# A change to a kernel

A Trainium2 kernel in raw Bass. Each change is traced through the code before it is run; then its result is given, and at the end why.

## The inputs

The reference program's inputs, by name, type and shape:

~~~text
x: float32 [32, 64, 128]
ctx_1024: float32 [32, 64, 128]
mask_Bx1x1xS2_bk0: bool [32, 1, 1, 64]
L0_xattn_Wq: float32 [128, 128]
L0_xattn_Wk: float32 [128, 128]
L0_xattn_Wv: float32 [128, 128]
L0_xattn_Wo: float32 [128, 128]
L0_ffn_router_w: float32 [16, 128]
L0_ffn_router_bias: float32 [16]
L0_ffn_up_proj: float32 [16, 128, 64]
L0_ffn_gate_proj: float32 [16, 128, 64]
L0_ffn_down_proj: float32 [16, 64, 128]
L0_ffn_sh_gate: float32 [128, 128]
L0_ffn_sh_up: float32 [128, 128]
L0_ffn_sh_down: float32 [128, 128]
~~~

## The kernel

This version passes the check below. Parts that the changes do not touch are left out, as marked.

~~~python
from contextlib import ExitStack
import numpy as np
import concourse.bass as bass
from concourse import mybir
F32 = mybir.dt.float32
F32R = mybir.dt.float32r
U8 = mybir.dt.uint8
U32 = mybir.dt.uint32
ALU = mybir.AluOpType
ACT = mybir.ActivationFunctionType
AX_X = mybir.AxisListType.X
P = 128
BATCHES, S, D = 32, 64, 128
HEADS, DK = 16, 8
TOKENS = BATCHES * S
TILES = TOKENS // P
BPT = P // S
HG = HEADS // 2
HQ = HG // 2
QROWS = HQ * DK
ROWS = BPT * QROWS
PAIRS = HEADS // 2
DV = DK + 1
PW = 32
EXPERTS, E_DIM = 16, 64
EPAIRS = EXPERTS // 2
UNITS = EPAIRS + 1
GT = 4
GROUPS = TILES // GT
GN = GT * P
SPREADS = 4
LN_EPS = 1e-5
W_MOE = 3 * UNITS * P
W_UNIT = 3 * P
W_STEP = W_MOE // TILES
PARTS = (slice(0, GT), slice(GT, 2 * GT), slice(2 * GT, TILES))
SCORE_SCALE = float(DK) ** 0.5
def build_program(nc, x, ctx_nat, ctx_t, mask_row, mask_col, w_att, w_moe, consts, out):
    stack = ExitStack()
    with stack:
        def sb(name, shape, dt=F32):
            return stack.enter_context(nc.sbuf_tensor(name, shape, dt))
        def sem(name):
            return stack.enter_context(nc.semaphore(name))
# ... lines 45 to 52 left out
        wr_sb, bias_row_sb = (w_att_sb[:, 4 * D + i * EXPERTS:4 * D + (i + 1) * EXPERTS] for i in range(2))
# ... lines 54 to 69 left out
        ones_sb = sb("ones_sb", [P, P])
# ... lines 71 to 102 left out
        xt2 = [sb(f"xt2_{p}", [P, P]) for p in range(2)]
        top_v = sb("top_v", [P, TILES, 8])
        top_i = sb("top_i", [P, TILES, 8], U32)
# ... lines 106 to 118 left out
        w_rows = nc.dram_tensor("w_rows", [EXPERTS, TILES, P], F32).ap()
        banks = [stack.enter_context(nc.psum_tensor(f"bank{i}", [P, GN], F32)) for i in range(8)]
# ... lines 121 to 167 left out
        s_att = sem("s_att")
# ... lines 169 to 171 left out
        s_x1 = sem("s_x1")
# ... lines 173 to 178 left out
        s_xt2 = sem("s_xt2")
        s_xt2_hi = sem("s_xt2_hi")
        s_xt2_lo = sem("s_xt2_lo")
        s_w_hi = sem("s_w_hi")
        s_w_lo = sem("s_w_lo")
        s_logit = sem("s_logit")
        s_top_v = sem("s_top_v")
        s_top_i = sem("s_top_i")
# ... lines 187 to 192 left out
        s_ct_sb = sem("s_ct_sb")
# ... lines 194 to 213 left out
        def score_bank(tile, g):
            return score_ps[(2 * tile + g) % 3]
        pt_ps = [banks[7], banks[0]]
        pvt_ps = banks[1][:, 0:2 * P]
        pv_ps = banks[1][:, 2 * P:]
        at_ps, wo_ps, tail_ps = banks[2][:, 0:P], banks[2][:, P:2 * P], banks[4][:, 0:P]
        gate_ps = [banks[5], banks[7]]
        up_ps = [banks[6], banks[0]]
        logit_ps = banks[2][:, 2 * P:2 * P + EXPERTS]
        ct_ps = [banks[4][0:GT * EXPERTS, 2 * P:3 * P], banks[4][0:GT * EXPERTS, 2 * P:3 * P], banks[2][:, 0:P]]
        moe_ps = banks[3]
        yt_ps = banks[4]
        yt_half = [banks[4], banks[1]]
        LEAD = -1
        STEPS = 4
        def peel(step, t):
            step(t, t % 2, lambda lag: 0 <= t - lag < TILES)
        def pipeline(eng, step):
            for t in range(LEAD + 1, TILES):
                step(t, t % 2, lambda lag: 0 <= t - lag < TILES)
        def expert_slots(eng, slot, first):
            for m in range(first, UNITS):
                slot(0, m)
            with eng.Fori(0, GROUPS - 1) as i:
                for m in range(UNITS):
                    slot(i + 1, m)
            for m in range(2):
                slot(GROUPS, m)
        def exists(g, m, back=0):
            n = g * UNITS + m - back if isinstance(g, int) else 0
            return 0 <= n < GROUPS * UNITS
        def back_to_buffer(m):
            return {0: 1, 1: 3}.get(m, 2)
        def last_half(h):
            first = (GROUPS - 1) * GT + h * GT // 2
            return slice(first, first + GT // 2)
        def hid_pieces(g, m):
            last_unit = isinstance(g, int) and (g, m) == (GROUPS, 0)
            return [slice(h * GN // 2, (h + 1) * GN // 2) for h in range(2)] if last_unit else [slice(0, GN)]
        def wait_hid(eng, g, m):
            if m == 0:
                eng.wait_ge(s_hid_u, g * UNITS + 1)
            elif m > 0:
                eng.wait_ge(s_hid, g * EPAIRS + m)
            else:
                eng.wait_ge(s_hid, g * EPAIRS + (m + 1))
        def weigh_experts(part):
            tiles = PARTS[part]
            for k, dst in ((0, comb), (1, comb_b)):
                last = nc.gpsimd.tensor_tensor(dst[:, tiles, :], dst[:, tiles, :],
                                               w_top[:, tiles, k:k + 1].broadcast_to([P, tiles.stop - tiles.start, EXPERTS]),
                                               ALU.mult)
            last.then_inc(s_route[part], 1)
        def join_experts(pool, part):
            tiles = PARTS[part]
            pool.wait_ge(s_route[part], 1)
            nc.gpsimd.tensor_tensor(comb[:, tiles, :], comb[:, tiles, :], comb_b[:, tiles, :], ALU.add)\
                .then_inc(s_comb[part], 1)
        def w_slice(w, u, kind):
            c = (3 * u + kind) * P
            return w[:, c:c + P]
        block = stack.enter_context(nc.Block())
        @block.sync
        def _(sp):
# ... lines 278 to 291 left out
            def store_rows(part):
                sp.wait_ge(s_ct_sb, part + 1)
                sp.dma_start(w_rows[:, PARTS[part], :].rearrange("e t k -> t e k"), comb_t[part][:, :]).then_inc(s_w_rows, 16)
            def spread_weights(n):
                g, pair = divmod(n, EPAIRS)
                if n >= SPREADS:
                    sp.wait_ge(s_hid, n - SPREADS + 1)
                for e in range(2):
                    rows = w_rows[2 * pair + e, g * GT:(g + 1) * GT, :]
                    sp.dma_start(spread[n % SPREADS][e * E_DIM:(e + 1) * E_DIM, :],
                                 rows.rearrange("(o t) k -> o (t k)", o=1).broadcast_to([E_DIM, GN]))\
                        .then_inc(s_spread[n % SPREADS], 16)
            def store_result(n):
                sp.wait_ge(s_y, n + 1)
                tiles = slice(n * GT, (n + 1) * GT) if n < GROUPS - 1 else last_half(n - (GROUPS - 1))
                sp.dma_start(out_view[:, tiles, :], x_sb[:, tiles, :]).then_inc(s_out, 16)
            store_rows(0)
            sp.wait_ge(s_w_rows, 16)
            for n in range(GROUPS * EPAIRS):
                if n == SPREADS:
                    store_rows(1)
                if n == EPAIRS:
                    sp.wait_ge(s_w_rows, 32)
                if n == EPAIRS + SPREADS:
                    store_rows(2)
                    sp.wait_ge(s_w_rows, 48)
                spread_weights(n)
                if n >= EPAIRS and n % EPAIRS == SPREADS + 1:
                    store_result(n // EPAIRS - 1)
            for n in range(GROUPS - 1, GROUPS + 1):
                store_result(n)
            sp.wait_ge(s_out, 16 * (GROUPS + 1))
        @block.gpsimd
        def _(pool):
            nc.gpsimd.memset(ones_sb[:, :], 1.0).then_inc(s_half, 1)
            nc.gpsimd.memset(neg_half[:, :], -0.5).then_inc(s_half, 1)
            nc.gpsimd.memset(eps_sb[:, :], LN_EPS).then_inc(s_half, 1)
            nc.gpsimd.memset(v_all[:, TILES // 2:, :, :, :, :].rearrange("p t b j e d -> p (t b j e d)"), 0.0)\
                .then_inc(s_zero[1], 1)
            pool.wait_ge(s_half, 3)
            def rstd1_of(g):
                p = g % 2
                pool.wait_ge(s_mv1, g + 1)
                nc.gpsimd.tensor_tensor(veps1[p][:, :], mv1[p][:, :, 1], eps_sb[:, :], ALU.add).then_inc(s_veps1, 1)
                pool.wait_ge(s_veps1, g + 1)
                nc.gpsimd.tensor_tensor(rstd1[p][:, :], veps1[p][:, :], neg_half[:, :], ALU.pow).then_inc(s_rstd1, 1)
            def mix_of(g):
                mix = mix_all[:, g * GT:(g + 1) * GT, :]
                blk = mix.rearrange("p t (b s) -> p (t b) s", b=BPT)
                pool.wait_ge(s_mrow, g + 1)
                nc.gpsimd.tensor_tensor(
                    blk, blk,
                    inv_half[:, g * GT * BPT:(g + 1) * GT * BPT].rearrange("p (b o) -> p b o", o=1)
                    .broadcast_to([P, GT * BPT, S]), ALU.mult).then_inc(s_mean, 1)
                pool.wait_ge(s_mean, g + 1)
                nc.gpsimd.tensor_tensor(mix, mix, ident_sb.rearrange("p (o s) -> p o s", o=1).broadcast_to([P, GT, P]),
                                        ALU.add).then_inc(s_mix, 1)
            def q_block(t, p, first):
                if not first:
                    pool.wait_ge(s_score[1], t - 1)
                nc.gpsimd.tensor_tensor(
                    q_blk[p][:, :, :, :],
                    q_all[:, bass.ds(t, 1), :, :].rearrange("p o g (c s) -> p (o g) c s", c=1).broadcast_to([P, 2, BPT, S]),
                    batch_mask_sb.rearrange("p (o b e) -> p o b e", o=1, e=1).broadcast_to([P, 2, BPT, S]), ALU.mult)
            def k_blocks(t, p):
                nc.gpsimd.tensor_tensor(
                    k_blk[p][:, :, :, :],
                    k_all[:, bass.ds(t, 1), :, :].rearrange("p o j (h s) -> p (o j) h s", h=1).broadcast_to([P, 2, HQ, S]),
                    hmask_sb.rearrange("p (o h e) -> p o h e", o=1, e=1).broadcast_to([P, 2, HQ, S]),
                    ALU.mult).then_inc(s_blk, 1)
            rstd1_of(0)
            pool.wait_ge(s_const, 16)
            pool.wait_ge(s_ihalf, 1)
            for g in range(GROUPS):
                mix_of(g)
                if g == GROUPS - 2:
                    pool.wait_ge(s_q_sb, 1)
                    pool.wait_ge(s_k_sb, 1)
                    q_block(0, 0, first=True)
                    k_blocks(0, 0)
                if g + 1 < GROUPS:
                    rstd1_of(g + 1)
            q_block(1, 1, first=True)
            k_blocks(1, 1)
            pool.wait_ge(s_q_sb, GROUPS)
            pool.wait_ge(s_k_sb, GROUPS)
            LOW_WEIGHTS = ((0, 1, 2), (3, 4), (5, 6), (7, 8))
            def low_weights(u):
                cols = slice(u * W_UNIT, (u + 1) * W_UNIT)
                pool.wait_ge(s_w_hi, min(TILES, -(-(u + 1) * W_UNIT // W_STEP)))
                nc.gpsimd.tensor_tensor(w_lo[:, cols], w_moe_sb[:, cols], w_hi[:, cols].bitcast(F32),
                                        ALU.subtract).then_inc(s_w_lo, 1)
            def norm2(t, p):
                pool.wait_ge(s_mv2, t + 1)
                nc.gpsimd.tensor_tensor(veps2[p][:, :], mv2[p][:, 1:2], eps_sb[:, 0:1], ALU.add).then_inc(s_veps2, 1)
                pool.wait_ge(s_veps2, t + 1)
                nc.gpsimd.tensor_tensor(rstd2[p][:, :], veps2[p][:, :], neg_half[:, 0:1], ALU.pow).then_inc(s_rstd2, 1)
                pool.wait_ge(s_rstd2, t + 1)
                nc.gpsimd.tensor_scalar(bias2[p][:, :], mv2[p][:, 0:1], rstd2[p][:, :], -1.0, ALU.mult,
                                        ALU.mult).then_inc(s_bias2, 1)
            def low_tokens(t, p):
                cols = bass.ds(t * P, P)
                pool.wait_ge(s_xt2_hi, t + 1)
                nc.gpsimd.tensor_tensor(xt2_lo[:, cols], xt2[p][:, :], xt2_hi[:, cols].bitcast(F32),
                                        ALU.subtract).then_inc(s_xt2_lo, 1)
            def weigh_part(part):
                pool.wait_ge(s_w_top, part + 1)
                weigh_experts(part)
                join_experts(pool, part)
            def step(t, p, on):
                if on(-2):
                    q_block(t + 2, p, first=False)
                if on(2):
                    norm2(t - 2, p)
                if on(-2):
                    k_blocks(t + 2, p)
                elif t == TILES - 2:
                    for u in range(3):
                        low_weights(u)
                elif t == TILES - 1:
                    for u in range(3, 5):
                        low_weights(u)
                if on(4):
                    low_tokens(t - 4, p)
                if t in (2 * GT + 2, 3 * GT + 2):
                    weigh_part(t // GT - 2)
            pool.wait_ge(s_wmoe, 16)
            pipeline(pool, step)
            norm2(TILES - 2, 0)
            low_tokens(TILES - 4, 0)
            low_weights(5)
            low_weights(6)
            low_tokens(TILES - 3, 1)
            low_weights(7)
            low_weights(8)
            norm2(TILES - 1, 1)
            low_tokens(TILES - 2, 0)
            low_tokens(TILES - 1, 1)
            weigh_part(2)
        @block.scalar
        def _(act):
            act.dma_start(mcol8[:, :], mask_col).then_inc(s_mask_col, 16)
            act.dma_start(mrow8[:, :], mask_row.broadcast_to([P, TOKENS])).then_inc(s_mask_row, 16)
            act.dma_start(w_att_sb[:, :], w_att).then_inc(s_wproj, 16)
            def mask_row_of(g):
                nc.scalar.copy(mix_all[:, g * GT:(g + 1) * GT, :].rearrange("p t k -> p (t k)"),
                               mrow8[:, g * GN:(g + 1) * GN]).then_inc(s_mrow, 1)
            act.wait_ge(s_mask_row, 16)
            mask_row_of(0)
            act.wait_ge(s_vcol, 1)
            def mask_ctx(g):
                act.wait_ge(s_ctx[g % 2], 16 * (g // 2 + 1))
                if g >= 2:
                    act.wait_ge(s_cmix, g - 1)
                for i in range(GT):
                    last = nc.scalar.mul(ctxv_sb[g % 2][:, i, :], ctx_sb[g % 2][:, i, :],
                                         valid_col[:, g * GT + i:g * GT + i + 1])
                last.then_inc(s_ctxv, 1)
            def project(g, p):
                act.wait_ge(s_xt, g + 1)
                nc.scalar.copy(xt_sb[p][:, :], xt_ps[:, :]).then_inc(s_xt_sb, 1)
                if g + 1 < GROUPS:
                    mask_row_of(g + 1)
                act.wait_ge(s_cmix, g + 1)
                nc.scalar.copy(cmix_sb[p][:, :], cmix_ps[:, :]).then_inc(s_cmix_sb, 1)
                if g + 1 < GROUPS:
                    mask_ctx(g + 1)
                else:
                    peel(step, LEAD)
                act.wait_ge(s_q, g + 1)
                nc.scalar.copy(q_all[:, g * GT:(g + 1) * GT, :, :].rearrange("p t g s -> p g t s"),
                               q_ps[:, :].rearrange("p (g t s) -> p g t s", g=2, t=GT)).then_inc(s_q_sb, 1)
                act.wait_ge(s_k, g + 1)
                nc.scalar.copy(k_all[:, g * GT:(g + 1) * GT, :, :].rearrange("p t g s -> p g t s"),
                               k_ps[:, :].rearrange("p (g t s) -> p g t s", g=2, t=GT)).then_inc(s_k_sb, 1)
            mask_ctx(0)
            def high_weights(t):
                cols = bass.ds(t * W_STEP, W_STEP)
                nc.scalar.copy(w_hi[:, cols], w_moe_sb[:, cols]).then_inc(s_w_hi, 1)
            def transposed(t, p, h):
                act.wait_ge(s_pt[h], t + 1)
                nc.scalar.copy(prob_t[p][:, h * GT:(h + 1) * GT, :],
                               pt_ps[h][:, :].rearrange("p (j q) -> p j q", q=P)).then_inc(s_pt_sb[h], 1)
            def exponentials(t, p, g):
                act.wait_ge(s_sub[g], t + 1)
                nc.scalar.activation(prob[p][:, g * GN:(g + 1) * GN], prob[p][:, g * GN:(g + 1) * GN], ACT.Exp,
                                     scale=SCORE_SCALE).then_inc(s_exp[g], 1)
            def attention_to_sbuf(t, p):
                act.wait_ge(s_at, t + 1)
                nc.scalar.copy(att_t[p][:, :], at_ps[:, 0:P]).then_inc(s_at_sb, 1)
            def normalized(t, p):
                act.wait_ge(s_bias2, t + 1)
                nc.scalar.activation(xn2[p][:, :], x_sb[:, bass.ds(t, 1), :].rearrange("p o d -> p (o d)"),
                                     ACT.Identity, scale=rstd2[p][:, :], bias=bias2[p][:, :]).then_inc(s_xn2, 1)
            def values_to_sbuf(t):
                act.wait_ge(s_pvt, t + 1)
                nc.scalar.copy(pvt_sb[:, :], pvt_ps).then_inc(s_pvt_sb, 1)
            def tokens_to_sbuf(t, p):
                act.wait_ge(s_xt2, t + 1)
                cols = bass.ds(t * P, P)
                nc.scalar.copy(xt2[p][:, :], tail_ps[:, 0:P])
                nc.scalar.copy(xt2_hi[:, cols], tail_ps[:, 0:P]).then_inc(s_xt2_hi, 1)
            def step(t, p, on):
                q = 1 - p
                if t in (2 * GT + 1, 3 * GT + 1):
                    tanh_of(t // GT - 2)
                if on(0):
                    transposed(t, p, 0)
                    transposed(t, p, 1)
                if on(1):
                    attention_to_sbuf(t - 1, q)
                if on(2):
                    normalized(t - 2, p)
                if on(-1):
                    exponentials(t + 1, q, 0)
                if on(0):
                    values_to_sbuf(t)
                if on(3):
                    tokens_to_sbuf(t - 3, q)
                if t in (2 * GT + 3,):
                    weights_to_sbuf(0)
                if on(-1):
                    exponentials(t + 1, q, 1)
                if t >= 0:
                    high_weights(t)
            def tanh_of(part):
                tiles = PARTS[part]
                act.wait_ge(s_top_f, tiles.stop // GT)
                nc.scalar.activation(half_tanh[:, tiles], gap[:, tiles], ACT.Tanh, scale=0.5).then_inc(s_tanh, 1)
            for g in range(GROUPS):
                project(g, g % 2)
            def silu(g, m):
                n, r = g * UNITS + m, m % 2
                act.wait_ge(s_gate, n + 1)
                if exists(g, m, back=2):
                    act.wait_ge(s_hid_u, n - back_to_buffer(m) + 1)
                nc.scalar.activation(sig[r][:, :], gate_ps[r][:, :], ACT.Silu).then_inc(s_sig, 1)
            def high_part(g, m):
                n, k = g * UNITS + m, (m - 1) % 3
                wait_hid(act, g, m - 1)
                if exists(g, m, back=4):
                    act.wait_ge(s_down, n - 3)
                for cols in hid_pieces(g, m):
                    nc.scalar.copy(hid_hi[k][:, cols], hid[k][:, cols]).then_inc(s_hid_hi, 1)
            def weights_to_sbuf(part):
                act.wait_ge(s_ct, part + 1)
                nc.scalar.copy(comb_t[part][:, :], ct_ps[part]).then_inc(s_ct_sb, 1)
            def slot(g, m):
                if m == 2 and exists(g, m, back=UNITS):
                    act.wait_ge(s_down, g * UNITS)
                    nc.scalar.copy(moe_t[:, :], moe_ps[:, :]).then_inc(s_moe_sb, 1)
                if exists(g, m):
                    silu(g, m)
                if exists(g, m, back=1):
                    high_part(g, m)
                if isinstance(g, int) and (g, m) == (0, UNITS - 1):
                    weights_to_sbuf(2)
            act.wait_ge(s_wmoe, 16)
            for t in range(LEAD + 1, TILES - 1):
                peel(step, t)
            t, p = TILES - 1, (TILES - 1) % 2
            transposed(t, p, 0)
            transposed(t, p, 1)
            attention_to_sbuf(t - 1, 1 - p)
            silu(0, 0)
            silu(0, 1)
            high_weights(t)
            values_to_sbuf(t)
            high_part(0, 1)
            tokens_to_sbuf(t - 3, 1 - p)
            weights_to_sbuf(1)
            normalized(t - 2, p)
            slot(0, 2)
            normalized(t - 1, 1 - p)
            slot(0, 3)
            attention_to_sbuf(t, p)
            tokens_to_sbuf(t - 2, p)
            slot(0, 4)
            normalized(t, p)
            tokens_to_sbuf(t - 1, 1 - p)
            slot(0, 5)
            tokens_to_sbuf(t, p)
            slot(0, 6)
            tanh_of(2)
            expert_slots(act, slot, 7)
            act.wait_ge(s_down, GROUPS * UNITS)
            for h in range(2):
                cols = slice(h * GN // 2, (h + 1) * GN // 2)
                nc.scalar.copy(moe_t[:, cols], moe_ps[:, cols]).then_inc(s_moe_sb, 1)
        @block.vector
        def _(dve):
            def norm1(g, p):
                dve.wait_ge(s_x[g], 16)
                for i in range(GT):
                    nc.vector.bn_stats(stats1[p][:, i, :], x_sb[:, g * GT + i, :]).then_inc(s_stat1, 1)
                dve.wait_ge(s_stat1, (g + 1) * GT)
                for i in range(GT):
                    last = nc.vector.bn_aggr(mv1[p][:, i, :], stats1[p][:, i, :])
                last.then_inc(s_mv1, 1)
# ... lines 591 to 605 left out
            dve.wait_ge(s_nvalid, 1)
            nc.vector.tensor_scalar(n_valid[:, :], count_ps[:, 0:BATCHES], 0.5, 1.0, ALU.mult, ALU.max).then_inc(s_cnt, 1)
            nc.vector.tensor_scalar(none_valid[:, :], count_ps[:, 0:BATCHES], 0.0, None, ALU.is_equal).then_inc(s_cnt, 1)
            dve.wait_ge(s_cnt, 2)
# ... lines 610 to 625 left out
            def top_two(part):
                tiles = PARTS[part]
                shape = [P, tiles.stop - tiles.start, EXPERTS]
                iota_bc = iota_sb.rearrange("p (o e) -> p o e", o=1).broadcast_to(shape)
                dve.wait_ge(s_top_f, tiles.stop // GT)
                for k, dst in ((0, comb), (1, comb_b)):
                    nc.vector.tensor_tensor(dst[:, tiles, :], iota_bc, top_f[:, tiles, k:k + 1].broadcast_to(shape),
                                            ALU.is_equal)
            def two_weights(part):
                dve.wait_ge(s_tanh, part + 1)
                for k, sign in ((0, -0.5), (1, 0.5)):
                    last = nc.vector.tensor_scalar(w_top[:, PARTS[part], k], half_tanh[:, PARTS[part]], sign, 0.5,
                                                   ALU.mult, ALU.add)
                last.then_inc(s_w_top, 1)
            def residual(t, p):
                x1 = x_sb[:, t, :]
                dve.wait_ge(s_wo, t + 1)
                nc.vector.tensor_tensor(x1, x1, wo_ps[:, 0:D], ALU.add).then_inc(s_x1, 1)
            def moments2(t, p):
                dve.wait_ge(s_x1, t + 1)
                nc.vector.memset(pause[:, 4 + p:5 + p], 0.0)
                nc.vector.bn_stats(stats2[p][:, :], x_sb[:, t, :]).then_inc(s_stat2, 1)
            def mean_and_variance(t, p):
                dve.wait_ge(s_stat2, t + 1)
                nc.vector.memset(pause[:, 6 + p:7 + p], 0.0)
                nc.vector.bn_aggr(mv2[p][:, :], stats2[p][:, :]).then_inc(s_mv2, 1)
            def largest(t):
                dve.wait_ge(s_logit, t + 1)
                nc.vector.max(top_v[:, t, :], logit_ps).then_inc(s_top_v, 1)
            def largest_index(t, p):
                dve.wait_ge(s_top_v, t + 1)
                nc.vector.memset(pause[:, 2 + p:3 + p], 0.0)
                nc.vector.max_index(top_i[:, t, :], top_v[:, t, :], logit_ps).then_inc(s_top_i, 1)
                if t % GT == GT - 1:
                    tiles = slice(t + 1 - GT, t + 1)
                    nc.vector.tensor_tensor(gap[:, tiles], top_v[:, tiles, 1], top_v[:, tiles, 0], ALU.subtract)
                    dve.wait_ge(s_top_i, t + 1)
                    nc.vector.tensor_copy(top_f[:, tiles, :], top_i[:, tiles, 0:2]).then_inc(s_top_f, 1)
            def attention(t, p):
                pv = pv_ps.rearrange("p (j w) -> p j w", w=PW)[:, :, 0:2 * DV].rearrange("p j (e d) -> p j e d", e=2)
                dve.wait_ge(s_pv, t + 1)
                nc.vector.reciprocal(inv_den[p][:, :].rearrange("p (j e) -> p j e", e=2), pv[:, :, :, DK]).then_inc(s_iden, 1)
                dve.wait_ge(s_iden, t + 1)
                nc.vector.tensor_tensor(
                    att[p][:, :, :].rearrange("p (j e) d -> p j e d", e=2), pv[:, :, :, 0:DK],
                    inv_den[p][:, :].rearrange("p (j e o) -> p j e o", e=2, o=1).broadcast_to([P, PAIRS, 2, DK]),
                    ALU.mult).then_inc(s_att, 1)
            def below_maximum(t, p, g):
                score = score_bank(t, g)[:, :].rearrange("p (h s) -> p h s", s=S)
                dve.wait_ge(s_score[g], t + 1)
                nc.vector.tensor_reduce(smax[p][:, g * HG:(g + 1) * HG], score, AX_X, ALU.max).then_inc(s_max[g], 1)
                dve.wait_ge(s_max[g], t + 1)
                nc.vector.tensor_tensor(
                    prob[p][:, g * GN:(g + 1) * GN].rearrange("p (h s) -> p h s", s=S), score,
                    smax[p][:, g * HG:(g + 1) * HG].rearrange("p (h o) -> p h o", o=1).broadcast_to([P, HG, S]),
                    ALU.subtract).then_inc(s_sub[g], 1)
            def step(t, p, on):
                q = 1 - p
                if on(2):
                    residual(t - 2, p)
                if on(5):
                    largest(t - 5)
                if on(2):
                    moments2(t - 2, p)
                if on(5):
                    largest_index(t - 5, q)
                if on(2):
                    mean_and_variance(t - 2, p)
                if on(1):
                    attention(t - 1, q)
                if on(-1):
                    below_maximum(t + 1, q, 0)
                    below_maximum(t + 1, q, 1)
                if t in (2 * GT, 3 * GT):
                    top_two(t // GT - 2)
                if t in (2 * GT + 1, 3 * GT + 1):
                    two_weights(t // GT - 2)
# ... lines 703 to 721 left out
            def result(g):
                rows = x_sb[:, bass.ds(g * GT, GT), :]
                dve.wait_ge(s_yt, g + 1)
                nc.vector.tensor_tensor(rows, yt_ps[:, :].rearrange("p (t d) -> p t d", d=D), rows,
                                        ALU.add).then_inc(s_y, 1)
            def product(g, m):
                n, r = g * UNITS + m, m % 2
                dve.wait_ge(s_sig, n + 1)
                dve.wait_ge(s_up, n + 1)
                dst = hid_u[r] if m > 0 else hid[m % 3]
                nc.vector.tensor_tensor(dst[:, :], sig[r][:, :], up_ps[r][:, :], ALU.mult).then_inc(s_hid_u, 1)
            def low_part(g, m):
                n, k = g * UNITS + m, (m - 1) % 3
                if exists(g, m, back=4):
                    dve.wait_ge(s_down, n - 3)
                for h, cols in enumerate(hid_pieces(g, m)):
                    dve.wait_ge(s_hid_hi, n + h)
                    nc.vector.tensor_tensor(hid_lo[k][:, cols], hid[k][:, cols], hid_hi[k][:, cols].bitcast(F32),
                                            ALU.subtract).then_inc(s_hid_lo, 1)
            def weighted(g, m):
                n, r = g * UNITS + m, m % 2
                dve.wait_ge(s_hid_u, n + 1)
                k, turns = (m - 1) % SPREADS, EPAIRS // SPREADS
                dve.wait_ge(s_spread[k], (g * turns + (m - 1) // SPREADS + 1) * 32)
                nc.vector.tensor_tensor(hid[m % 3][:, :], hid_u[r][:, :], spread[k], ALU.mult).then_inc(s_hid, 1)
            def slot(g, m):
                if exists(g, m):
                    product(g, m)
                if exists(g, m, back=1):
                    low_part(g, m)
                if exists(g, m) and m > 0:
                    weighted(g, m)
                if m == 3 and exists(g, m, back=UNITS):
                    result(g - 1)
            pipeline(dve, step)
            t, p = TILES - 1, (TILES - 1) % 2
            product(0, 0)
            residual(t - 1, 1 - p)
            largest(t - 4)
            moments2(t - 1, 1 - p)
            largest_index(t - 4, p)
            mean_and_variance(t - 1, 1 - p)
            product(0, 1)
            low_part(0, 1)
            weighted(0, 1)
            attention(t, p)
            slot(0, 2)
            largest(t - 3)
            largest_index(t - 3, 1 - p)
            slot(0, 3)
            residual(t, p)
            largest(t - 2)
            moments2(t, p)
            largest_index(t - 2, p)
            mean_and_variance(t, p)
            slot(0, 4)
            largest(t - 1)
            largest_index(t - 1, 1 - p)
            slot(0, 5)
            largest(t)
            largest_index(t, p)
            slot(0, 6)
            top_two(2)
            two_weights(2)
            expert_slots(dve, slot, 7)
            for h in range(2):
                rows = x_sb[:, last_half(h), :]
                dve.wait_ge(s_yt, GROUPS + h)
                nc.vector.tensor_tensor(rows, yt_half[h][:, 0:GN // 2].rearrange("p (t d) -> p t d", d=D), rows,
                                        ALU.add).then_inc(s_y, 1)
        @block.tensor
        def _(pe):
            def keep_busy(products):
                for _ in range(products):
                    nc.tensor.matmul(score_ps[0][:, 0:P], ones_sb[:, :], ones_sb[:, :], start=True, stop=True)
# ... lines 797 to 799 left out
            nc.tensor.matmul(count_ps[:, 0:BATCHES], ones_sb[:, :], valid_key[:, :], start=True,
                             stop=True).then_inc(s_nvalid, 1)
            keep_busy(5)
            pe.wait_ge(s_const, 16)
            def project(g, p, first=False):
                if first:
                    pe.wait_ge(s_wproj, 16)
# ... lines 807 to 827 left out
                for w, src, have, dst, drained, made in ((wq_sb, xt_sb, s_xt_sb, q_ps, s_q_sb, s_q),
# ... lines 829 to 840 left out
                    last.then_inc(made, 1)
            def values_as_rows(t):
                pe.wait_ge(s_pvt_sb, t + 1)
                for g in range(2):
                    last = nc.tensor.transpose(pv_ps[:, g * P:(g + 1) * P], pvt_sb[:, g * P:(g + 1) * P], ident_sb)
                last.then_inc(s_pv, 1)
            def attention_transposed(t, p):
                pe.wait_ge(s_att, t + 1)
                if t > 0:
                    pe.wait_ge(s_x1, t)
                nc.tensor.transpose(at_ps, att[p][:, :, :].rearrange("p h d -> p (h d)"), ident_sb).then_inc(s_at, 1)
            def output_projection(t, p):
                pe.wait_ge(s_at_sb, t + 1)
                nc.tensor.matmul(wo_ps, att_t[p][:, :], wo_sb, start=True, stop=True).then_inc(s_wo, 1)
            def norm_transposed(t, p):
                pe.wait_ge(s_xn2, t + 1)
                if t > 0:
                    pe.wait_ge(s_xt2_hi, t)
                nc.tensor.transpose(tail_ps, xn2[p][:, :], ident_sb).then_inc(s_xt2, 1)
            def router(t, p, summed):
                pe.wait_ge(s_xt2_hi, t + 1)
                pe.wait_ge(s_x1, summed)
                if t > 0:
                    pe.wait_ge(s_top_i, t)
                nc.tensor.matmul(logit_ps, ones_sb[:, :], bias_row_sb, start=True, stop=False)
                nc.tensor.matmul(logit_ps, xt2[p][:, :], wr_sb, start=False, stop=True).then_inc(s_logit, 1)
            def transposes(t, p, h):
                pe.wait_ge(s_exp[h], t + 1)
                for j in range(GT):
                    c = (h * GT + j) * P
                    last = nc.tensor.transpose(pt_ps[h][:, j * P:(j + 1) * P], prob[p][:, c:c + P], ident_sb)
                last.then_inc(s_pt[h], 1)
            def values(t, p):
                for h in range(2):
                    pe.wait_ge(s_pt_sb[h], t + 1)
                    for c in range(GT):
                        j = h * GT + c
                        for b in range(BPT):
                            last = nc.tensor.matmul(
                                pvt_ps[c * PW:c * PW + 2 * DV, h * P + b * S:h * P + (b + 1) * S],
                                v_all[:, t, b, j, :, :].rearrange("p e d -> p (e d)"),
                                prob_t[p][:, j, b * S:(b + 1) * S], start=True, stop=True, tile_position=(0, c * PW))
                last.then_inc(s_pvt, 1)
# ... lines 884 to 896 left out
            def step(t, p, on):
                q = 1 - p
                pe.wait_ge(s_blk, t + 2)
                if t == 0:
                    pe.wait_ge(s_q_sb, GROUPS)
                scores(t + 1, q)
                if on(1):
                    if t == 1:
                        pe.wait_ge(s_v_sb, GROUPS)
                    values_as_rows(t - 1)
                if on(0):
                    transposes(t, p, 0)
                    transposes(t, p, 1)
                if on(4):
                    router(t - 4, p, t - 1)
                if t == 2 * GT + 3:
                    weights_as_rows(0)
                if on(3):
                    norm_transposed(t - 3, q)
                if on(1):
                    attention_transposed(t - 1, q)
                if on(0):
                    if t == 0:
                        pe.wait_ge(s_vden, 2)
                    if t % GT == 0:
                        pe.wait_ge(s_v_sb, t // GT + 1)
                    values(t, p)
                if on(1):
                    output_projection(t - 1, q)
                if t == 2 * GT + 3:
                    pe.wait_ge(s_ct_sb, 1)
            for g in range(GROUPS):
                if g == GROUPS - 1:
                    peel(step, LEAD)
                project(g, g % 2, first=g == 0)
            def three_products(out, w_parts, moving_parts, start, stop):
                (wh, wl), (mh, ml) = w_parts, moving_parts
                for k, (w, moving) in enumerate(((wh, mh), (wh, ml), (wl, mh))):
                    last = nc.tensor.matmul(out, w, moving, start=start and k == 0, stop=stop and k == 2)
                return last
            def sums_as_rows():
                for k in range(GT):
                    last = nc.tensor.transpose(yt_ps[:, k * P:(k + 1) * P], moe_t[:, k * P:(k + 1) * P], ident_sb)
                last.then_inc(s_yt, 1)
            def weights_as_rows(part):
                pe.wait_ge(s_comb[part], 1)
                if part == 2:
                    pe.wait_ge(s_x1, TILES)
                nc.tensor.transpose(ct_ps[part], comb[:, PARTS[part], :].rearrange("p t e -> p (t e)"),
                                    ident_sb).then_inc(s_ct, 1)
            def gate(g, m):
                n, r = g * UNITS + m, m % 2
                if m == 0:
                    pe.wait_ge(s_xt2_lo, g * GT + GT)
                if isinstance(g, int):
                    pe.wait_ge(s_w_lo, m + 1)
                if exists(g, m, back=2):
                    pe.wait_ge(s_sig, n - back_to_buffer(m) + 1)
                three_products(gate_ps[r][:, :], (w_slice(w_hi, m, 0), w_slice(w_lo, m, 0)), x_parts(g),
                               True, True).then_inc(s_gate, 1)
            def up(g, m):
                n, r = g * UNITS + m, m % 2
                if exists(g, m, back=2):
                    pe.wait_ge(s_hid_u, n - back_to_buffer(m) + 1)
                three_products(up_ps[r][:, :], (w_slice(w_hi, m, 1), w_slice(w_lo, m, 1)), x_parts(g),
                               True, True).then_inc(s_up, 1)
            def x_parts(g):
                return xt2_hi[:, bass.ds(g * GN, GN)], xt2_lo[:, bass.ds(g * GN, GN)]
            def slot(g, m):
                if exists(g, m):
                    gate(g, m)
                    up(g, m)
                down(g, m)
                if isinstance(g, int) and (g, m) == (0, UNITS - 1):
                    pe.wait_ge(s_top_i, TILES)
                    weights_as_rows(2)
            def down(g, m):
                n = g * UNITS + m
                if exists(g, m, back=2):
                    u = (m - 2) % UNITS
                    if u == 0 and exists(g, m, back=UNITS):
                        pe.wait_ge(s_moe_sb, g)
                    for h, cols in enumerate(hid_pieces(g, m - 1)):
                        pe.wait_ge(s_hid_lo, n - 1 + h)
                        last = three_products(moe_ps[:, cols], (w_slice(w_hi, u, 2), w_slice(w_lo, u, 2)),
                                              (hid_hi[u % 3][:, cols], hid_lo[u % 3][:, cols]), u == 0,
                                              u == UNITS - 1 and cols.stop == GN)
                    last.then_inc(s_down, 1)
                    if u == 0 and exists(g, m, back=UNITS):
                        sums_as_rows()
            for t in range(LEAD + 1, TILES - 1):
                peel(step, t)
            t, p = TILES - 1, (TILES - 1) % 2
            pe.wait_ge(s_sub[0], TILES)
            gate(0, 0)
            transposes(t, p, 0)
            values_as_rows(t - 1)
            pe.wait_ge(s_sub[1], TILES)
            up(0, 0)
            router(t - 4, p, t - 1)
            transposes(t, p, 1)
            weights_as_rows(1)
            norm_transposed(t - 3, 1 - p)
            attention_transposed(t - 1, 1 - p)
            pe.wait_ge(s_pt_sb[0], TILES)
            gate(0, 1)
            values(t, p)
            up(0, 1)
            output_projection(t - 1, 1 - p)
            gate(0, 2)
            up(0, 2)
            values_as_rows(t)
            down(0, 2)
            gate(0, 3)
            router(t - 3, 1 - p, t)
            up(0, 3)
            pe.wait_ge(s_ct_sb, 2)
            norm_transposed(t - 2, p)
            pe.wait_ge(s_top_i, t - 2)
            attention_transposed(t, p)
            down(0, 3)
            gate(0, 4)
            router(t - 2, p, t)
            output_projection(t, p)
            up(0, 4)
            norm_transposed(t - 1, 1 - p)
            down(0, 4)
            gate(0, 5)
            router(t - 1, 1 - p, TILES)
            up(0, 5)
            norm_transposed(t, p)
            down(0, 5)
            gate(0, 6)
            router(t, p, TILES)
            up(0, 6)
            down(0, 6)
            expert_slots(pe, slot, 7)
            for h in range(2):
                pe.wait_ge(s_moe_sb, GROUPS + h)
                for k in range(GT // 2):
                    c = (h * GT // 2 + k) * P
                    last = nc.tensor.transpose(yt_half[h][:, k * P:(k + 1) * P], moe_t[:, c:c + P], ident_sb)
                last.then_inc(s_yt, 1)
def host_layout(inputs):
# ... lines 1041 to 1045 left out
    def pairs(w):
        return w.transpose(1, 0, 2).reshape(D, EPAIRS, P)
    gate = np.concatenate([a["L0_ffn_sh_gate"].T[:, None, :], pairs(a["L0_ffn_gate_proj"])], axis=1)
    up = np.concatenate([a["L0_ffn_sh_up"].T[:, None, :], pairs(a["L0_ffn_up_proj"])], axis=1)
    down = np.concatenate([a["L0_ffn_sh_down"].T[:, None, :],
                           a["L0_ffn_down_proj"].reshape(EPAIRS, P, D).transpose(1, 0, 2)], axis=1)
# ... lines 1052 to 1060 left out
    iota = np.tile(np.arange(EXPERTS, dtype=np.float32), (P, 1))
# ... lines 1062 to 1068 left out
def kernel(**inputs):
# ... lines 1070 to 1073 left out
    args = {n: nc.dram_tensor(n, a.shape, mybir.dt.from_np(a.dtype), kind="ExternalInput").ap()
            for n, a in arrays.items()}
    out = nc.dram_tensor("out", (TOKENS, D), F32, kind="ExternalOutput").ap()
# ... lines 1077 to 1080 left out
~~~

## The check

Each version is built for the chip and then run in the instruction-level simulator with its race detector on. The run must end, and the outputs must be finite and agree with the reference within bounds. A version can fail by a data race, a semaphore race, a deadlock, NaN or inf, wrong values, a read of memory that it has not written, or a refusal by the build. The simulator fills memory that was never written with NaN and refuses most reads of bytes that still belong to an earlier tile.

## Change 1, to the kernel above

~~~diff
--- before.py
+++ after.py
@@ -220,6 +220,7 @@
         gate_ps = [banks[5], banks[7]]
         up_ps = [banks[6], banks[0]]
         logit_ps = banks[2][:, 2 * P:2 * P + EXPERTS]
+        last_logit_ps = banks[1][:, 0:EXPERTS]
         ct_ps = [banks[4][0:GT * EXPERTS, 2 * P:3 * P], banks[4][0:GT * EXPERTS, 2 * P:3 * P], banks[2][:, 0:P]]
         moe_ps = banks[3]
         yt_ps = banks[4]
@@ -232,11 +233,11 @@
             for t in range(LEAD + 1, TILES):
                 step(t, t % 2, lambda lag: 0 <= t - lag < TILES)
         def expert_slots(eng, slot, first):
-            for m in range(first, UNITS):
-                slot(0, m)
-            with eng.Fori(0, GROUPS - 1) as i:
+            for n in range(first, 2 * UNITS):
+                slot(n // UNITS, n % UNITS)
+            with eng.Fori(0, GROUPS - 2) as i:
                 for m in range(UNITS):
-                    slot(i + 1, m)
+                    slot(i + 2, m)
             for m in range(2):
                 slot(GROUPS, m)
         def exists(g, m, back=0):
@@ -312,8 +313,9 @@
                     store_rows(1)
                 if n == EPAIRS:
                     sp.wait_ge(s_w_rows, 32)
-                if n == EPAIRS + SPREADS:
+                if n == 2 * EPAIRS - 2:
                     store_rows(2)
+                if n == 2 * EPAIRS:
                     sp.wait_ge(s_w_rows, 48)
                 spread_weights(n)
                 if n >= EPAIRS and n % EPAIRS == SPREADS + 1:
@@ -375,10 +377,9 @@
             k_blocks(1, 1)
             pool.wait_ge(s_q_sb, GROUPS)
             pool.wait_ge(s_k_sb, GROUPS)
-            LOW_WEIGHTS = ((0, 1, 2), (3, 4), (5, 6), (7, 8))
-            def low_weights(u):
-                cols = slice(u * W_UNIT, (u + 1) * W_UNIT)
-                pool.wait_ge(s_w_hi, min(TILES, -(-(u + 1) * W_UNIT // W_STEP)))
+            def low_weights(t):
+                cols = slice(t * W_STEP, (t + 1) * W_STEP)
+                pool.wait_ge(s_w_hi, t + 1)
                 nc.gpsimd.tensor_tensor(w_lo[:, cols], w_moe_sb[:, cols], w_hi[:, cols].bitcast(F32),
                                         ALU.subtract).then_inc(s_w_lo, 1)
             def norm2(t, p):
@@ -401,16 +402,12 @@
             def step(t, p, on):
                 if on(-2):
                     q_block(t + 2, p, first=False)
+                if on(1):
+                    low_weights(t - 1)
                 if on(2):
                     norm2(t - 2, p)
                 if on(-2):
                     k_blocks(t + 2, p)
-                elif t == TILES - 2:
-                    for u in range(3):
-                        low_weights(u)
-                elif t == TILES - 1:
-                    for u in range(3, 5):
-                        low_weights(u)
                 if on(4):
                     low_tokens(t - 4, p)
                 if t in (2 * GT + 2, 3 * GT + 2):
@@ -419,13 +416,10 @@
             pipeline(pool, step)
             norm2(TILES - 2, 0)
             low_tokens(TILES - 4, 0)
-            low_weights(5)
-            low_weights(6)
+            low_weights(TILES - 1)
             low_tokens(TILES - 3, 1)
-            low_weights(7)
-            low_weights(8)
+            low_tokens(TILES - 2, 0)
             norm2(TILES - 1, 1)
-            low_tokens(TILES - 2, 0)
             low_tokens(TILES - 1, 1)
             weigh_part(2)
         @block.scalar
@@ -544,7 +538,9 @@
                     silu(g, m)
                 if exists(g, m, back=1):
                     high_part(g, m)
-                if isinstance(g, int) and (g, m) == (0, UNITS - 1):
+                if isinstance(g, int) and (g, m) == (1, 0):
+                    tanh_of(2)
+                if isinstance(g, int) and (g, m) == (1, 2):
                     weights_to_sbuf(2)
             act.wait_ge(s_wmoe, 16)
             for t in range(LEAD + 1, TILES - 1):
@@ -554,25 +550,24 @@
             transposed(t, p, 1)
             attention_to_sbuf(t - 1, 1 - p)
             silu(0, 0)
+            values_to_sbuf(t)
             silu(0, 1)
             high_weights(t)
-            values_to_sbuf(t)
             high_part(0, 1)
             tokens_to_sbuf(t - 3, 1 - p)
             weights_to_sbuf(1)
+            slot(0, 2)
             normalized(t - 2, p)
-            slot(0, 2)
-            normalized(t - 1, 1 - p)
             slot(0, 3)
             attention_to_sbuf(t, p)
             tokens_to_sbuf(t - 2, p)
+            normalized(t - 1, 1 - p)
             slot(0, 4)
-            normalized(t, p)
             tokens_to_sbuf(t - 1, 1 - p)
             slot(0, 5)
+            normalized(t, p)
+            slot(0, 6)
             tokens_to_sbuf(t, p)
-            slot(0, 6)
-            tanh_of(2)
             expert_slots(act, slot, 7)
             act.wait_ge(s_down, GROUPS * UNITS)
             for h in range(2):
@@ -649,13 +644,15 @@
                 dve.wait_ge(s_stat2, t + 1)
                 nc.vector.memset(pause[:, 6 + p:7 + p], 0.0)
                 nc.vector.bn_aggr(mv2[p][:, :], stats2[p][:, :]).then_inc(s_mv2, 1)
+            def logits_of(t):
+                return logit_ps if t < TILES - GT else last_logit_ps
             def largest(t):
                 dve.wait_ge(s_logit, t + 1)
-                nc.vector.max(top_v[:, t, :], logit_ps).then_inc(s_top_v, 1)
+                nc.vector.max(top_v[:, t, :], logits_of(t)).then_inc(s_top_v, 1)
             def largest_index(t, p):
                 dve.wait_ge(s_top_v, t + 1)
                 nc.vector.memset(pause[:, 2 + p:3 + p], 0.0)
-                nc.vector.max_index(top_i[:, t, :], top_v[:, t, :], logit_ps).then_inc(s_top_i, 1)
+                nc.vector.max_index(top_i[:, t, :], top_v[:, t, :], logits_of(t)).then_inc(s_top_i, 1)
                 if t % GT == GT - 1:
                     tiles = slice(t + 1 - GT, t + 1)
                     nc.vector.tensor_tensor(gap[:, tiles], top_v[:, tiles, 1], top_v[:, tiles, 0], ALU.subtract)
@@ -757,33 +754,36 @@
             t, p = TILES - 1, (TILES - 1) % 2
             product(0, 0)
             residual(t - 1, 1 - p)
-            largest(t - 4)
             moments2(t - 1, 1 - p)
-            largest_index(t - 4, p)
             mean_and_variance(t - 1, 1 - p)
             product(0, 1)
             low_part(0, 1)
             weighted(0, 1)
+            largest(t - 4)
+            largest_index(t - 4, p)
             attention(t, p)
             slot(0, 2)
+            slot(0, 3)
             largest(t - 3)
             largest_index(t - 3, 1 - p)
-            slot(0, 3)
+            slot(0, 4)
             residual(t, p)
             largest(t - 2)
             moments2(t, p)
             largest_index(t - 2, p)
             mean_and_variance(t, p)
-            slot(0, 4)
+            slot(0, 5)
             largest(t - 1)
             largest_index(t - 1, 1 - p)
-            slot(0, 5)
+            slot(0, 6)
+            slot(0, 7)
             largest(t)
             largest_index(t, p)
-            slot(0, 6)
+            slot(0, 8)
+            slot(1, 0)
             top_two(2)
             two_weights(2)
-            expert_slots(dve, slot, 7)
+            expert_slots(dve, slot, UNITS + 1)
             for h in range(2):
                 rows = x_sb[:, last_half(h), :]
                 dve.wait_ge(s_yt, GROUPS + h)
@@ -846,6 +846,8 @@
                 last.then_inc(s_pv, 1)
             def attention_transposed(t, p):
                 pe.wait_ge(s_att, t + 1)
+                if t >= TILES - 2:
+                    pe.wait_ge(s_top_i, t - 3)
                 if t > 0:
                     pe.wait_ge(s_x1, t)
                 nc.tensor.transpose(at_ps, att[p][:, :, :].rearrange("p h d -> p (h d)"), ident_sb).then_inc(s_at, 1)
@@ -857,13 +859,20 @@
                 if t > 0:
                     pe.wait_ge(s_xt2_hi, t)
                 nc.tensor.transpose(tail_ps, xn2[p][:, :], ident_sb).then_inc(s_xt2, 1)
-            def router(t, p, summed):
+            def logits(out, t, p):
+                nc.tensor.matmul(out, ones_sb[:, :], bias_row_sb, start=True, stop=False)
+                nc.tensor.matmul(out, xt2[p][:, :], wr_sb, start=False, stop=True).then_inc(s_logit, 1)
+            def router(t, p):
                 pe.wait_ge(s_xt2_hi, t + 1)
-                pe.wait_ge(s_x1, summed)
+                pe.wait_ge(s_x1, t + 3 if t < TILES - GT - 1 else TILES - 1)
                 if t > 0:
                     pe.wait_ge(s_top_i, t)
-                nc.tensor.matmul(logit_ps, ones_sb[:, :], bias_row_sb, start=True, stop=False)
-                nc.tensor.matmul(logit_ps, xt2[p][:, :], wr_sb, start=False, stop=True).then_inc(s_logit, 1)
+                logits(logit_ps, t, p)
+            def last_router(t, p):
+                pe.wait_ge(s_xt2_hi, t + 1)
+                pe.wait_ge(s_att, TILES)
+                pe.wait_ge(s_top_i, t)
+                logits(last_logit_ps, t, p)
             def transposes(t, p, h):
                 pe.wait_ge(s_exp[h], t + 1)
                 for j in range(GT):
@@ -908,9 +917,11 @@
                     transposes(t, p, 0)
                     transposes(t, p, 1)
                 if on(4):
-                    router(t - 4, p, t - 1)
+                    router(t - 4, p)
                 if t == 2 * GT + 3:
                     weights_as_rows(0)
+                if t == 2 * GT + 4:
+                    pe.wait_ge(s_ct_sb, 1)
                 if on(3):
                     norm_transposed(t - 3, q)
                 if on(1):
@@ -923,8 +934,6 @@
                     values(t, p)
                 if on(1):
                     output_projection(t - 1, q)
-                if t == 2 * GT + 3:
-                    pe.wait_ge(s_ct_sb, 1)
             for g in range(GROUPS):
                 if g == GROUPS - 1:
                     peel(step, LEAD)
@@ -948,8 +957,8 @@
                 n, r = g * UNITS + m, m % 2
                 if m == 0:
                     pe.wait_ge(s_xt2_lo, g * GT + GT)
-                if isinstance(g, int):
-                    pe.wait_ge(s_w_lo, m + 1)
+                if isinstance(g, int) and g == 0:
+                    pe.wait_ge(s_w_lo, -(-(m + 1) * W_UNIT // W_STEP))
                 if exists(g, m, back=2):
                     pe.wait_ge(s_sig, n - back_to_buffer(m) + 1)
                 three_products(gate_ps[r][:, :], (w_slice(w_hi, m, 0), w_slice(w_lo, m, 0)), x_parts(g),
@@ -967,8 +976,7 @@
                     gate(g, m)
                     up(g, m)
                 down(g, m)
-                if isinstance(g, int) and (g, m) == (0, UNITS - 1):
-                    pe.wait_ge(s_top_i, TILES)
+                if isinstance(g, int) and (g, m) == (1, 2):
                     weights_as_rows(2)
             def down(g, m):
                 n = g * UNITS + m
@@ -991,46 +999,48 @@
             gate(0, 0)
             transposes(t, p, 0)
             values_as_rows(t - 1)
+            transposes(t, p, 1)
             pe.wait_ge(s_sub[1], TILES)
             up(0, 0)
-            router(t - 4, p, t - 1)
-            transposes(t, p, 1)
+            attention_transposed(t - 1, 1 - p)
             weights_as_rows(1)
             norm_transposed(t - 3, 1 - p)
-            attention_transposed(t - 1, 1 - p)
             pe.wait_ge(s_pt_sb[0], TILES)
             gate(0, 1)
+            output_projection(t - 1, 1 - p)
             values(t, p)
             up(0, 1)
-            output_projection(t - 1, 1 - p)
             gate(0, 2)
+            router(t - 4, p)
+            values_as_rows(t)
             up(0, 2)
-            values_as_rows(t)
             down(0, 2)
             gate(0, 3)
-            router(t - 3, 1 - p, t)
+            attention_transposed(t, p)
             up(0, 3)
+            last_router(t - 3, 1 - p)
             pe.wait_ge(s_ct_sb, 2)
             norm_transposed(t - 2, p)
-            pe.wait_ge(s_top_i, t - 2)
-            attention_transposed(t, p)
             down(0, 3)
             gate(0, 4)
-            router(t - 2, p, t)
             output_projection(t, p)
             up(0, 4)
+            last_router(t - 2, p)
             norm_transposed(t - 1, 1 - p)
             down(0, 4)
             gate(0, 5)
-            router(t - 1, 1 - p, TILES)
             up(0, 5)
-            norm_transposed(t, p)
+            last_router(t - 1, 1 - p)
             down(0, 5)
             gate(0, 6)
-            router(t, p, TILES)
             up(0, 6)
+            norm_transposed(t, p)
             down(0, 6)
-            expert_slots(pe, slot, 7)
+            gate(0, 7)
+            up(0, 7)
+            last_router(t, p)
+            down(0, 7)
+            expert_slots(pe, slot, 8)
             for h in range(2):
                 pe.wait_ge(s_moe_sb, GROUPS + h)
                 for k in range(GT // 2):
~~~

### Trace

1. Hunks, in order.
- New `last_logit_ps = banks[1][:, 0:EXPERTS]`.
- `expert_slots`: flat range up to 2*UNITS, then `Fori(0, GROUPS - 2)` with `slot(i + 2, m)`.
- SP: `store_rows(2)` at n = 14, the `s_w_rows` 48 wait at n = 16.
- Pool: `low_weights` per W_STEP, one per step before `norm2`; tail reordered around `xt2` and `s_w_lo`.
- ACT: `tanh_of(2)` at (1,0), `weights_to_sbuf(2)` at (1,2); tail order of `normalized`, `tokens_to_sbuf`, `values_to_sbuf` changed.
- DVE: `logits_of`; tail reordered, ending with `slot(1, 0)` and `expert_slots(..., UNITS + 1)`.
- PE: extra `s_top_i` wait in `attention_transposed`, `router` and `last_router`, the `s_ct_sb` 1 wait moved to step 12, `gate` counts, `weights_as_rows(2)` at (1,2), tail reordered.

2. Constants: TILES 16, GT 4, GROUPS 4, UNITS 9, EPAIRS 8, W_UNIT 384, W_MOE 3456, W_STEP 216. In `expert_slots`, ACT starts at 7, PE at 8 after manual unit (0,7), and DVE at 10 after manual `slot(1, 0)`. All reach (1,8); the loop then runs g = 2, 3, and (4,0), (4,1) follow. No unit is skipped or doubled.

3. Are the weight counts enough? `gate(0, m)` waits for ceil((m+1)*384/216): 2, 4, 6, 8, 9, 11, 13, 15, 16. Columns of unit m end at (m+1)*384, so these cover gate, up and down slices. Pool makes 15 increments in steps 1 to 15 and the 16th in the tail. Pool step t needs `high_weights(t-1)`, the end of ACT step t-1, whose latest Pool demand is `norm2(t-3)` from Pool step t-1. No cycle.

4. Can SP block? Spreads 8..15 serve g = 1 and need only 32. `store_rows(2)` before spread 14 waits for `s_ct_sb` 3. This needs PE and ACT slot (1,2), DVE `two_weights(2)` after `slot(1, 0)`, and `tanh_of(2)` in ACT slot (1,0). None needs spread 14, the weight for (1,7). `store_result(0)` at n = 13 needs `result(0)` in DVE slot (1,3), which uses spread 10. SP advances, and spread 16 is the first to read PARTS[2].

5. Banks 1 and 2. `router(11)` waits `s_x1` 15, so `wo_ps` of tile 14 has been read; `output_projection(14)` waited for `s_at_sb` 15. `attention_transposed(14)` waits `s_top_i` 11 and `attention_transposed(15)` waits 12, so DVE has left `logit_ps`. `last_router` waits `s_att` 16, after which DVE no longer reads `pv_ps`; ACT has read `pvt_ps` of tile 15 because `values_as_rows(15)` waited for it. Each later `last_router(t)` waits `s_top_i` t. In bank 2, `weights_as_rows(2)` waits `s_x1` 16 and `s_comb[2]`, which lies after every `largest_index`. These closures hold.

6. Bank 4. `weights_as_rows(1)` follows `transposes(15, p, 1)`, which waits `s_exp[1]` 16, and ACT issued `tokens_to_sbuf(11)` before that exponential; the PSUM page of the Trainium skill calls the ScalarE queue strict FIFO. `norm_transposed(13)` waits `s_ct_sb` 2 before rewriting the bank.

7. Tail progress. PE: `output_projection(14)` needs `attention_to_sbuf(14)`, which ACT runs first. `values(15)` feeds `values_to_sbuf(15)`, and `silu(0, 1)` has `gate(0, 1)` already. `norm_transposed(13)` needs `normalized(13)`, which follows ACT slot (0,2), whose needs (`gate` 3, `s_hid` 1) are met. `last_router(13)` needs `s_top_i` 13, made before DVE slot (0,4); `last_router(15)` needs `tokens_to_sbuf(15)`, after ACT slot (0,6). No cycle appears.

8. Who protects `xt2[p]`? Two buffers exist. ACT writes one in `nc.scalar.copy(xt2[p][:, :], tail_ps[:, 0:P])`; PE reads it in the router; Pool reads it in `low_tokens`: `tensor_tensor(xt2_lo[:, cols], xt2[p][:, :], ...)`. The PE side is closed: `router(11)` precedes `norm_transposed(13)`, whose `s_xt2` 14 `tokens_to_sbuf(13)` awaits. `last_router(12)` and `last_router(13)` likewise precede `norm_transposed(14)` and `(15)`.

9. The Pool side has no direct wait, since `tokens_to_sbuf` waits only `s_xt2`. In the steady loop, ACT step t runs `normalized(t-2)` first, waiting `s_bias2` t-1. Pool's `norm2(t-2)` in step t follows `low_tokens(t-5)` of step t-1, the previous user of the buffer for tile t-3. A middle trip, t = 8: ACT writes tile 5 into `xt2[1]` after `s_bias2` 7, made after `low_tokens(3)` in Pool step 7. For tile 12, `s_comb[1]` from Pool step 14, after `low_tokens(10)`, reaches ACT through `weights_as_rows(1)` and then `norm_transposed(12)`.

10. Tile 13 in the new tail. It writes `xt2[1]`, last holding tile 11. Pool step 15 is `low_weights(14)`, `norm2(13, 1)`, `low_tokens(11, 1)`; `norm2(14, 0)` follows. The old ACT order had `normalized(t - 1, ...)`, that is `s_bias2` 15, before `tokens_to_sbuf(13)`. Now the order is `normalized(t - 2, p)`, `slot(0, 3)`, `attention_to_sbuf(t, p)`, `tokens_to_sbuf(t - 2, p)`, and only then `normalized(t - 1, 1 - p)`. The latest Pool event known is `s_bias2` 14, issued before `low_tokens(11)`.

11. Does another path close it? PE before `norm_transposed(13)` waits `s_w_lo` at most 8 (Pool step 8), `s_xt2_lo` 4, `s_comb[1]` (step 14) and `s_xn2` 14, which rests on `s_bias2` 14. DVE work up to there takes weights through `s_spread`, from parts 0 and 1. `s_x1` 15, `s_att` 16 and `s_top_i` 12 carry nothing later from Pool. `low_tokens(11)` itself waits only `s_xt2_hi` 12. Its read of `xt2[1]` and ACT's write of tile 13 are therefore unordered.

12. The pattern repeats. `tokens_to_sbuf(14)` writes `xt2[0]` after `s_bias2` 15, made by `norm2(14)`, which precedes `low_tokens(12, 0)`. The old order ran `normalized(15)` first. PE by then waited `s_w_lo` 9, still far short of the sixteenth, the only later count that would show `low_tokens(12)` done. Tile 15 is closed: `normalized(15)` precedes it and `norm2(15)` follows `low_tokens(13)`.

13. Weighing: loops, counts, PSUM banks and progress check out. The ACT reorder drops the indirect ordering that guarded `xt2` against Pool, for tiles 13 and 14. The forecast is a data race on SBUF `xt2[1]`, ACT write against Pool read. Left-out lines of `scores` could not plausibly matter, as its last call precedes this tail.

Verdict before the run: it fails with a data race (chance of passing: 6 in 100).

### Result

The version failed with a data race.

~~~text
RaceCondition: Single-core race (core 0)
WRITE(xt2_1) without proper synchronization with prior op READ(xt2_1) which is Pool instruction #132, but this WRITE is only synchronized with Pool instructions through #131.
Prior Instruction I-421 :  PL TensorTensor wait:S[s_xt2_hi]>=12 out=[dt.float32r@xt2_lo_set+1408:[[2048, 128], [1, 128]]] in=[dt.float32@xt2_1_set:[[128, 128], [1, 128]], dt.float32@xt2_hi_set+1408:[[2048, 128], [1, 128]]] op=AluOpType.subtract  update:S[s_xt2_lo]++1
Current Instruction I-815 : ACT TensorCopy wait:S[s_xt2]>=14 out=[dt.float32@xt2_1_set:[[128, 128], [1, 128]]] in=[dt.float32@bank4_set:[[512, 128], [1, 128]]] 
~~~

## Trying a fix

Step 10 found this fault. I-421, Pool #132 with `s_xt2_hi` >= 12, is `low_tokens(11)`; I-815 with `s_xt2` >= 14 is ACT's write of tile 13 to `xt2[1]`, synchronized only through Pool #131. Step 12 names tile 14's twin; one wait mends both.

~~~diff
--- before.py
+++ after.py
@@ -482,4 +482,6 @@
                 nc.scalar.copy(pvt_sb[:, :], pvt_ps).then_inc(s_pvt_sb, 1)
             def tokens_to_sbuf(t, p):
+                if t > 1:
+                    act.wait_ge(s_xt2_lo, t - 1)
                 act.wait_ge(s_xt2, t + 1)
                 cols = bass.ds(t * P, P)
~~~

Count t - 1 is reached when `low_tokens(t - 2)`, the last Pool reader of the same buffer, completes: 12 for tile 13, 13 for tile 14. Those Pool steps need only `tokens_to_sbuf(t - 2)` and earlier `high_weights` and moments, all issued ahead of the new wait, so no cycle appears. Later increments follow the counted ones on Pool. The reordered tail may still hide a second race behind the first; rechecks of `mv2`, `rstd2`, `xn2` and banks 1, 2 and 4 found none. Chance of passing: 86 in 100.

The patched version passed the check.

The run confirms that no race remains for tile 13 or 14 and that the new waits cause no deadlock; the patched version was not run on a chip. The patch cures the fault. Where earlier waits already gave the order, as in the steady loop, it is redundant. For tiles 13 and 14 it holds the write, and the ACT calls queued behind it, until the Pool read has completed. The forecast's "need only" is false: Pool's loop also waits on `s_score[1]` and, in steps 10 and 14, `s_w_top`.

## Why change 1 failed

The rule that decides is the race detector's: a write to a buffer must be ordered after every earlier read of it on another engine. The Trainium skill's architecture page says the engines run in parallel and synchronize only through semaphores. Before the change, `normalized(t - 1, 1 - p)` stood ahead of `tokens_to_sbuf(t - 2, p)`, and its `s_bias2` wait gave that order. A chip could subtract from tile 13's tokens and corrupt `xt2_lo` of tile 11.

The trace in hindsight. The forecast was right. Steps 10 and 11 decided it, naming the buffer, the two accesses and the latest Pool event that ACT knew. Step 7 is false in "`attention_to_sbuf(14)`, which ACT runs first": two `transposed` calls precede it, so it is third in that tail. Step 9's "first" is likewise false of the whole ACT step, where the `transposed` calls and `attention_to_sbuf` come earlier; what its argument needs, `normalized(t-2)` before `tokens_to_sbuf(t-3)`, holds. Step 11 is false in "parts 0 and 1": before `norm_transposed(13)` the required weights are for unit (0,1) alone, and ACT's `slot(0, 3)`, which precedes `tokens_to_sbuf(13)`, adds unit (0,2); both are read from `PARTS[0]`. Neither changes the finding. The second race, tile 14 against `low_tokens(12)` in step 12, follows from the code, but no message named it, and no run tested it alone. The patched version's pass supports the bank, count and progress checks, in the simulator. Step 13's remark on `scores` rested on left-out lines.

To carry over. When calls on one engine's queue are reordered, list for each double-buffer write the last reader on every other engine, and check whether a moved call's wait was the only thing ordering that read.
